# A change to a kernel

A Trainium2 kernel in raw Bass. Each change is traced through the code before it is run; then its result is given, and at the end why.

## The inputs

From the reference program:

~~~python
kernel_name = 'mk_seq_preln_d1_jaxref_r4_95ad8f'
~~~

The reference program's inputs, by name, type and shape:

~~~text
L0_attn_hidden_states: float32 [1, 2048, 512]
L0_attn_Wq: float32 [512, 512]
L0_attn_Wk: float32 [512, 512]
L0_attn_Wv: float32 [512, 512]
L0_attn_Wb: float32 [512, 8]
L0_attn_conv_q: float32 [512, 4]
L0_attn_conv_k: float32 [512, 4]
L0_attn_conv_v: float32 [512, 4]
L0_attn_norm_w: float32 [64]
L0_attn_Wo: float32 [512, 512]
L0_ffn_gate_w: float32 [16, 512]
L0_ffn_expert_up_w: float32 [16, 704, 512]
L0_ffn_expert_down_w: float32 [16, 512, 352]
L0_ffn_shared_up_w: float32 [1408, 512]
L0_ffn_shared_down_w: float32 [512, 704]
~~~

## The kernel

This version passes the check below. Parts that the changes do not touch are left out, as marked.

~~~python
from contextlib import ExitStack
import concourse.bass as bass
from concourse import mybir
F32 = mybir.dt.float32
I32 = mybir.dt.int32
ALU = mybir.AluOpType
ACT = mybir.ActivationFunctionType
AX = mybir.AxisListType
P = 128
T, D = 2048, 512
H, DH = 8, 64
NT = T // P
DC = D // P
# ... lines 14 to 16 left out
E = 16
LN_EPS, L2_EPS, RMS_EPS = 1e-5, 1e-6, 1e-5
I = 352
IC = [P, P, I - 2 * P]
UPW = DC * 2 * I
DNW = len(IC) * D
def load_expert(eng, buf, up, down, loaded):
    eng.dma_start(buf[:, 0:UPW].rearrange("p (c n) -> p c n", c=DC),
                  up.rearrange("(c p) n -> p c n", p=P)).then_inc(loaded, 16)
    eng.dma_start(buf[:, UPW:UPW + 2 * D].rearrange("p (c n) -> p c n", c=2),
                  down[0:2 * P, :].rearrange("(c p) n -> p c n", p=P)).then_inc(loaded, 16)
    eng.dma_start(buf[0:IC[2], UPW + 2 * D:UPW + DNW], down[2 * P:I, :]).then_inc(loaded, 16)
PAIRS = NT // 2
PW = 2 * P
C = 64
HB = C // 2
SLOTS = 6
FIRST, LAST = -8, NT + 3
KQ_RING, KT_RING, VH_RING, NP_RING, TT_RING, ACC_RING = 4, 7, 5, 6, 4, 6
# ... lines 36 to 42 stand in the diff
def attention(nc, es, x_d, wq_d, wk_d, wv_d, wb_d, cq_d, ck_d, cv_d, nw_d, wo_d, gw_d, wup_d, wdn_d, region, xall, wsh,
              s_wsh, lg, acc_d, x2n_d, xs_d):
    def sb(name, shape, dt=F32):
        return es.enter_context(nc.sbuf_tensor(name, shape, dt))
    def sem(name):
        return es.enter_context(nc.semaphore(name))
    def dram(name, shape):
        return nc.dram_tensor(name, shape, F32, kind="Internal").ap()
# ... lines 51 to 65 left out
    xnT = [carve(DC, PW) for _ in range(2)]
    acc = [carve(PW) for _ in range(ACC_RING)]
    vT = carve(DC, PW)
# ... lines 69 to 75 stand in the diff
    r1, nm1 = sb("r1", [P, 2]), sb("nm1", [P, 2])
    kq = [sb(f"kq{i}", [P, 2 * DC, PW]) for i in range(KQ_RING)]
    ktok = [sb(f"ktok{i}", [P, D]) for i in range(KT_RING)]
# ... lines 79 to 94 left out
    x2r, x2n = [sb(f"x2r{i}", [P, D]) for i in range(2)], [sb(f"x2n{i}", [P, D]) for i in range(2)]
# ... lines 96 to 99 left out
    def bank(name, n=1):
        return es.enter_context(nc.psum_tensor(name, [P, n, D], F32))
    pProj, pS, pT0, pT1, pG, pC = bank("pProj"), bank("pS"), bank("pT0"), bank("pT1"), bank("pG", 2), bank("pC", 2)
    s_xl, s_no, s_la, s_x2l, s_x2s, s_xns, s_xk = ([sem(f"{n}{i}") for i in range(2)] for n in (
        "x_loaded", "gram_stored", "gram_lanes", "x_again", "x2_stored", "x2n_stored", "x2n_kept"))
    s_tt = [sem(f"inverse_loaded{i}") for i in range(TT_RING)]
    s_w3 = [sem(f"proj_w_loaded{i}") for i in range(3)]
    (s_wload, s_wo, s_const, s_zero, s_init, s_S0, s_zS, s_wos, s_zeroed, s_vo, s_back) = (sem(n) for n in (
        "w_loaded", "wo_loaded", "consts", "zeros_ready", "tables_ready", "S_started", "S_psum_zero", "wo_scaled",
        "slots_zeroed", "inverse_stored", "x2n_back"))
    (s_st1, s_r1, s_xn, s_xTp, s_xnT, s_bp, s_th, s_proj, s_raw, s_halo, s_conv, s_silu, s_ktp, s_ktc, s_ksq, s_kss,
     s_qtp, s_qsq, s_qss, s_vtp, s_vh, s_coef, s_qe, s_G, s_N, s_Pp, s_PT, s_I, s_Wp, s_W, s_Xp, s_X, s_TT,
     s_Rp, s_R, s_Up, s_U, s_Op, s_O, s_Sp, s_S, s_osq, s_so, s_on, s_oTp, s_oT, s_yp, s_x2, s_st2, s_r2, s_x2n,
     s_x2Tp, s_x2g, s_lgp, s_lg, s_QS, c_dve, c_pool, c_conv) = (sem(n) for n in (
# ... lines 114 to 134 left out
    def cols(n, w=DH):
        return slice(n * w, n * w + w)
# ... lines 137 to 142 left out
    def two_banks(ps, rows=slice(0, P)):
# ... lines 144 to 151 left out
    def grid(buf, off, *dims):
        whole = buf[:, :] if len(buf.shape) == 2 else buf
        return bass.AP(whole.tensor, whole.offset + off, [list(whole.ap[0])] + [list(d) for d in dims])
    with nc.Block() as block:
        @block.sync
# ... lines 157 to 163 stand in the diff
                sp.dma_start(xin[t % 2][:, :], xv[t]).then_inc(s_xl[t % 2], 16)
            def store_gram(t):
                sp.wait_ge(s_N, t + 1)
# ... lines 167 to 179 left out
            def load_inverse(t):
                least(sp, s_Up, 2 * (t - TT_RING) + 2)
                for b in range(4):
# ... lines 183 to 186 left out
                    if b % 2 == 0:
                        sp.dma_start(block_rows(NP[t % NP_RING], b)[:, :, 0:HB],
                                     td_d[t // 4][lanes, :].rearrange("g (i k) -> i g k", k=HB))\
# ... lines 190 to 196 stand in the diff
            order = ((1, wk_d), (2, wv_d), (0, wq_d))
            sp.dma_start(w3[:, 1], wk_d.rearrange("(c p) n -> p c n", p=P)).then_inc(s_w3[1], 16)
            sp.dma_start(wb[:, :, :], wb_d.rearrange("(c p) n -> p c n", p=P)).then_inc(s_wload, 16)
# ... lines 200 to 209 left out
            for u in range(FIRST, LAST):
                even = u % 2 == 0
                for s in range(SLOTS):
# ... lines 213 to 229 left out
                    if s == 2 and tile_ok(u - 2):
                        v = u - 2
                        sp.wait_ge(s_x2n, v + 1)
# ... lines 233 to 239 stand in the diff
                        sp.dma_start(x2r[u % 2][:, :], xv[u]).then_inc(s_x2l[u % 2], 16)
                    if s >= 4 and u % 4 == 3 and tile_ok(u + 1):
# ... lines 242 to 248 left out
                    if u == 12 and s == 0:
                        sp.wait_ge(s_I, NT // 4)
                        sp.wait_ge(s_silu, 3 * DC * PAIRS)
                        sp.wait_ge(s_proj, 3 * DC * PAIRS)
                        sp.wait_ge(s_vtp, NT)
                        sp.wait_ge(s_xTp, NT)
                        for i in range(2):
# ... lines 256 to 262 stand in the diff
            assert zeroed[0] == NQ
            for par in range(2):
                sp.wait_ge(s_x2s[par], 16 * NT // 2)
                sp.wait_ge(s_xns[par], 16 * NT // 2)
            sp.wait_ge(s_back, 16)
            sp.wait_ge(s_zeroed, 16 * NQ)
        @block.gpsimd
        def _(pool):
            links = [0]
            def link(ins):
                ins.then_inc(c_pool, 1)
                links[0] += 1
                pool.wait_ge(c_pool, links[0])
            pool.memset(ident[:, :], 0.0).then_inc(s_const, 1)
            pool.memset(causal[:, :], 1.0).then_inc(s_const, 1)
            pool.memset(zeros[:, :], 0.0).then_inc(s_const, 1)
            pool.memset(nhalf[:, :], -0.5).then_inc(s_zero, 1)
            pool.memset(raw[:, :, 0:HALO], 0.0).then_inc(s_halo, 3)
            pool.wait_ge(s_const, 3)
            pool.affine_select(out=ident[:, :], in_=ident[:, :], compare_op=ALU.not_equal, fill=1.0,
                               base=0, pattern=[[-1, P]], channel_multiplier=1).then_inc(s_const, 1)
            for c in range(2):
                link(pool.affine_select(out=causal[cols(c, C), :], in_=causal[cols(c, C), :], compare_op=ALU.is_ge, fill=0.0,
                                        base=0, pattern=[[1, C]], channel_multiplier=-1))
            pool.memset(nhalf[:, :], -0.5).then_inc(s_const, 1)
            pool.wait_ge(s_const, 5)
            def rstd1(p):
# ... lines 290 to 294 left out
                pool.tensor_scalar(nm1[:, :], nm1[:, :], -1.0, None, ALU.mult).then_inc(s_r1, 1)
# ... lines 296 to 300 left out
            def coefs(p):
# ... lines 302 to 310 left out
                pool.tensor_tensor(sqk[p % 2][:, :], sk[:, :], rk[:, :], ALU.mult).then_inc(s_coef, 1)
                link(pool.tensor_tensor(hb[:, :], hb[:, :], rk[:, :], ALU.mult))
                pool.tensor_tensor(ng[p % 4][:, :], hb[:, :], rk[:, :], ALU.mult).then_inc(s_coef, 1)
            def q_coefs(p):
                pool.wait_ge(s_qss, 2 * p + 2)
                least(pool, s_on, 2 * p - 6)
                pool.tensor_scalar(qe[p % 4][:, :], ssq[:, :], L2_EPS, DH * RMS_EPS, ALU.add, ALU.mult).then_inc(s_qe, 1)
            def scale_inverse(t):
                pool.wait_ge(s_X, 2 * t + 2)
                pool.wait_ge(s_coef, 2 * (t // 2) + 2)
                pool.tensor_tensor(half_major(TT[t % TT_RING][:, :]), half_major(TT[t % TT_RING][:, :]),
                                   heads_of(ng[t // 2 % 4], t), ALU.mult).then_inc(s_TT, 1)
            def o_norm(t):
# ... lines 324 to 330 left out
                pool.tensor_tensor(o, o, ro[:, :].unsqueeze(2).to_broadcast([P, H, DH]), ALU.mult).then_inc(s_on, 1)
            def rstd2(t):
# ... lines 333 to 337 left out
                pool.tensor_scalar(nm2[:, :], nm2[:, :], -1.0, None, ALU.mult).then_inc(s_r2, 1)
# ... lines 339 to 360 left out
        def _(act):
            def make_xn(t):
                act.wait_ge(s_r1, t // 2 + 1)
                act.activation(xin[t % 2][:, :], xin[t % 2][:, :], ACT.Identity, bias=nm1[:, t % 2:t % 2 + 1],
                               scale=r1[:, t % 2:t % 2 + 1]).then_inc(s_xn, 1)
            def xnT_copy(t):
                p = t // 2
                act.wait_ge(s_xTp, t + 1)
                least(act, s_proj, 3 * DC * (p - 1))
                least(act, s_bp, p - 1)
                act.activation(xnT[p % 2][:, :, tok(t)], quads(pT0[:, 0, :]), ACT.Copy).then_inc(s_xnT, 1)
            def tanh(p):
                act.wait_ge(s_bp, p + 1)
                least(act, s_coef, 2 * p)
                act.activation(th[:, :], pT0[:, 0, 0:2 * H], ACT.Tanh, scale=0.5).then_inc(s_th, 1)
# ... lines 376 to 497 left out
        def _(pe):
            def turn(bank_, src, done):
# ... lines 500 to 584 left out
            def merge_x(t):
                pe.wait_ge(s_W, 2 * t + 2)
                for g in range(H):
                    for c in range(2):
                        up = slice(C * c, C * c + HB)
# ... lines 590 to 638 left out
            def out_proj(t):
# ... lines 640 to 644 left out
                mm.then_inc(s_yp, 1)
# ... lines 646 to 649 left out
            def gate(t):
# ... lines 651 to 653 left out
                for k in range(DC):
                    mm = pe.matmul(pT1[:, 0, 0:E], x2g[:, k, :], gw[:, k, :], start=(k == 0), stop=(k == DC - 1))
                mm.then_inc(s_lgp, 1)
# ... lines 657 to 663 stand in the diff
                even = u % 2 == 0
                pk = (u + 6) // 2
# ... lines 666 to 722 left out
        def _(dve):
            links, convs = [0], [0]
            def link(ins):
                ins.then_inc(c_dve, 1)
                links[0] += 1
            def linked():
                dve.wait_ge(c_dve, links[0])
            def ln1_stats(p):
                least(dve, s_r1, p)
                for i in range(2):
                    dve.wait_ge(s_xl[i], 16 * (p + 1))
# ... lines 734 to 737 left out
            def conv(g):
                dve.wait_ge(s_raw, 2 * (g + 2))
                for j in range(TAPS - 1):
                    if j:
                        dve.wait_ge(c_conv, convs[0])
                    for h in range(2):
                        i = (g + h) % (3 * DC)
                        at = DC * (1, 2, 0)[i // DC] + i % DC
                        ins = dve.scalar_tensor_tensor(out=acc[(g + h) % ACC_RING], in0=raw[:, at, j:j + PW],
                                                       scalar=cw[:, at, j:j + 1], in1=acc[(g + h) % ACC_RING],
                                                       op0=ALU.mult, op1=ALU.add)
                        if j < TAPS - 2:
                            ins.then_inc(c_conv, 1)
                            convs[0] += 1
                        else:
                            ins.then_inc(s_conv, 1)
            def k_sums(t):
                dve.wait_ge(s_ksq, t + 1)
                least(dve, s_coef, 2 * (t // 2))
                dve.tensor_reduce(sk[:, cols(t % 2, H)], by_head(sq[t % 2][:, :]), AX.X, ALU.add).then_inc(s_kss, 1)
            def q_sums(t):
                dve.wait_ge(s_qsq, t + 1)
                least(dve, s_qe, t // 2)
                dve.tensor_reduce(ssq[:, cols(t % 2, H)], by_head(sq[t % 2][:, :]), AX.X, ALU.add).then_inc(s_qss, 1)
# ... lines 762 to 915 left out
            for u in range(FIRST, LAST):
# ... lines 917 to 921 left out
                for s in range(SLOTS):
# ... lines 923 to 957 left out
                    if u == -3 and s == 1:
                        dve.wait_ge(s_wo, 4 * 16)
                        for c in range(DC):
                            dve.tensor_scalar(wo[:, c, :], wo[:, c, :], nw[:, 0:1], None, ALU.mult).then_inc(s_wos, 1)
G, TOPG, K = 4, 2, 4
NE = E + 2
# ... lines 964 to 970 stand in the diff
    def part(*shape):
        size = 1
        for n in shape:
            size *= n
        ap = scratch[:, used[0]:used[0] + size]
        used[0] += size
        return ap.rearrange("p (a b) -> p a b", b=shape[1]) if len(shape) == 2 else ap
    mx, sm = part(NT), part(NT)
    z, sc = part(NT, E), part(NT, E)
    gs, grank, gsel = part(NT, G), part(NT, G), part(NT, G)
    rank, cmp_, sel = part(NT, E), part(NT, E), part(NT, E)
    before, ones = part(P), part(P)
# ... lines 983 to 994 stand in the diff
        act.wait_ge(s_z, 1)
        act.activation(z[:, :, :], z[:, :, :], ACT.Exp).then_inc(s_e, 1)
    def route_pool(pool):
        pool.memset(before[:, :], 1.0).then_inc(s_k, 1)
# ... lines 999 to 1004 stand in the diff
    def route_pe(pe):
        pe.wait_ge(s_k, 4)
        pe.wait_ge(s_sel, 1)
        flat = sel[:, :, :].rearrange("p t e -> p (t e)")
        pe.matmul(pre[:, :], before[:, :], flat, start=True, stop=True).then_inc(s_cnt, 1)
        pe.matmul(tot[:, :], ones[:, :], flat, start=True, stop=True).then_inc(s_cnt, 1)
    def route_dve(dve, between):
        n, links = [0], [0]
        def link(ins):
            ins.then_inc(s_d, 1)
            n[0] += 1
            dve.wait_ge(s_d, n[0])
            links[0] += 1
            between(links[0])
        def ranks(dst, v, count):
            link(dve.memset(dst, 0.0))
            for j in range(count):
                one = v[:, :, j:j + 1]
                tmp = cmp_[:, :, 0:count]
                ins = dve.tensor_tensor(tmp[:, :, 0:j + 1], one.to_broadcast([P, NT, j + 1]),
                                        v[:, :, 0:j + 1], ALU.is_gt)
                if j + 1 < count:
                    ins.then_inc(s_d, 1)
                    n[0] += 1
                    ins = dve.tensor_tensor(tmp[:, :, j + 1:], one.to_broadcast([P, NT, count - 1 - j]),
# ... lines 1030 to 1033 left out
        dve.tensor_tensor(z[:, :, :], lg[:, :, :], over(mx[:, :], E), ALU.subtract).then_inc(s_z, 1)
# ... lines 1035 to 1048 left out
        dve.tensor_scalar(sel[:, :, :], rank[:, :, :], float(K), None, ALU.is_lt).then_inc(s_sel, 1)
# ... lines 1050 to 1063 left out
        link(dve.tensor_scalar(nt[:, :], nti[:, :], 1.0, None, ALU.max))
        link(dve.tensor_tensor_scan(tinc[:, :], one_e[:, :], nt[:, :], 0.0, ALU.mult, ALU.add))
        link(dve.tensor_copy(tiles_to[:, :], tinc[0:1, :]))
# ... lines 1067 to 1080 stand in the diff
                               tinc[0:1, :].unsqueeze(1).to_broadcast([1, NQ, E]), ALU.is_ge))
        link(dve.tensor_reduce(qf[:, :], qc[:, :, :], AX.X, ALU.add))
        link(dve.tensor_scalar(qf[:, :], qf[:, :], float(E - 1), None, ALU.min))
        link(dve.tensor_copy(qexp[:, :], qf[:, :]))
        link(dve.tensor_copy(q3[:, :], qf[:, :]))
        for m in range(NS, E, NS):
            link(dve.tensor_scalar(qc[:, :, 0], qf[:, :], float(m), -float(NS), ALU.is_ge, ALU.mult))
# ... lines 1088 to 1094 stand in the diff
    UNITS = 2 * len(IC)
    def sb(name, shape, dt=F32):
        return es.enter_context(nc.sbuf_tensor(name, shape, dt))
    def sem(name):
        return es.enter_context(nc.semaphore(name))
# ... lines 1100 to 1108 stand in the diff
    xs = [sb(f"xs{i}", [P, D]) for i in range(2)]
    xsT = [sb(f"xsT{i}", [P, DC, P]) for i in range(2)]
# ... lines 1111 to 1142 stand in the diff
        return wsh[part][:, UPW + D * c:UPW + D * (c + 1)]
    def sdown(j):
        return pD[1 + j % SD]
    def run_slots(eng, body):
        body(0, 0)
        body(1, 1)
        with eng.Fori(1, (NQ - 3) // 2) as pair:
            body(2 * pair, 0)
            body(2 * pair + 1, 1)
        body(NQ - 3, 0)
        body(NQ - 2, 1)
        body(NQ - 1, 0)
        body(NQ, 1)
    def first(q):
        return isinstance(q, int) and q == 0
    def last(q):
        return isinstance(q, int) and q >= NQ - 1
    def end(q):
        return isinstance(q, int) and q == NQ
# ... lines 1162 to 1195 stand in the diff
            pool.memset(ident[:, :], 0.0).then_inc(s_id, 1)
# ... lines 1197 to 1229 stand in the diff
                for i in range(TPG):
                    act.wait_ge(s_xgp, TPG * gr + i + 1)
                    if gr >= 2:
                        act.wait_ge(s_sup, UNITS * (gr - 1))
                    act.activation(xg[gr % 2][:, :, P * i:P * i + P],
                                   pD[i][:, :].rearrange("p (c n) -> p c n", c=DC), ACT.Copy).then_inc(s_xg, 1)
# ... lines 1236 to 1241 left out
            def shared(stages):
                for stage, gr in stages:
                    if stage == "turn":
# ... lines 1245 to 1258 stand in the diff
                    act.activation(g[:, :], pG[0][:, 0:I], ACT.Silu).then_inc(s_g, 1)
                if not first(q):
                    act.wait_ge(s_aTp, q)
                    wait_pos(act, s_yp, q - 1)
# ... lines 1263 to 1282 stand in the diff
                    wait_pos(dve, s_sdn, TPG * gr)
                dve.wait_ge(s_ssg, u + 1)
                dve.tensor_tensor(sa[0:m, c, :], ssg[u % 2][0:m, :], pU[u % 2][0:m, :], ALU.mult)\
                   .then_inc(s_sa, 1)
            def accumulate(gr, i):
                j = TPG * gr + i
# ... lines 1289 to 1307 stand in the diff
                    if n < UNITS:
                        gated(gr, n)
# ... lines 1310 to 1316 stand in the diff
                            continue
                        if stage == "down":
# ... lines 1319 to 1351 stand in the diff
                        mm.then_inc(s_xgp, 1)
                def up(gr):
                    pe.wait_ge(s_xg, TPG * (gr + 1))
                    for j in range(UNITS):
                        part, c = divmod(j, len(IC))
                        u, m = UNITS * gr + j, IC[c]
                        wait_pos(pe, s_sa, u - 1)
                        for p, off in ((pG[u % 2], 0), (pU[u % 2], I)):
                            for k in range(DC):
                                mm = pe.matmul(p[0:m, :], wup(part, k)[:, off + P * c:off + P * c + m],
                                               xg[gr % 2][:, k, :], start=(k == 0), stop=(k == DC - 1))
# ... lines 1363 to 1369 stand in the diff
                            part, c = divmod(j, len(IC))
                            m = IC[c]
                            mm = pe.matmul(sdown(TPG * gr + i)[:, :], sa[0:m, j, P * i:P * i + P],
                                           wdn(part, c)[0:m, :], start=(j == 0), stop=(j == UNITS - 1))
                        mm.then_inc(s_sdn, 1)
                for stage, gr in stages:
                    if stage == "turn":
                        turn(gr)
                    elif stage == "up":
                        up(gr)
                    elif stage == "down":
                        down(gr)
# ... lines 1382 to 1396 stand in the diff
                    pe.wait_ge(s_xT, q + 1)
                    pe.wait_ge(s_w, expert * 48 + 48)
                    wait_pos(pe, s_g, q)
                    for k in range(DC):
                        mm = pe.matmul(pG[0][:, 0:I], xsT[par][:, k, :], w[:, bass.ds(slot, 1), 2 * I * k:2 * I * k + I],
                                       start=(k == 0), stop=(k == DC - 1))
                    mm.then_inc(s_gp, 1)
                if not first(q):
                    before = pe.value_load(qslot[0:1, bass.ds(q - 1, 1)], min_val=0, max_val=NS - 1)
                    down = w[:, bass.ds(before, 1), :]
                    pe.wait_ge(s_a, q)
                    wait_pos(pe, s_aT, 2 * (q - 1))
# ... lines 1409 to 1416 stand in the diff
                        mm = pe.matmul(pU[0][:, 0:I], xsT[par][:, k, :],
                                       w[:, bass.ds(slot, 1), 2 * I * k + I:2 * I * (k + 1)],
                                       start=(k == 0), stop=(k == DC - 1))
                    mm.then_inc(s_up, 1)
                if not first(q):
                    pe.wait_ge(s_aT, 2 * q)
                    wait_pos(pe, s_y, q - 1)
                    for c in range(3):
                        m = IC[c]
                        mm = pe.matmul(pYq[:, :], aT[0:m, c, :], down[0:m, :, UPW + D * c:UPW + D * (c + 1)],
                                       start=(c == 0), stop=(c == 2))
                    mm.then_inc(s_yp, 1)
# ... lines 1429 to 1460 stand in the diff
    import numpy as np
    import concourse.bacc as bacc
    from concourse.bass_utils import run_bass_kernel_spmd
    nc = bacc.Bacc("TRN2", target_bir_lowering=False, num_devices=1)
    laid = {n: np.asarray(inputs[n]) for n in _INS}
    laid['gate_T'] = np.asarray(inputs['L0_ffn_gate_w']).T
# ... lines 1467 to 1473 stand in the diff
        a = np.ascontiguousarray(a)
        arrays[f"in_{n}"] = a
        args.append(nc.dram_tensor(f"in_{n}", a.shape, mybir.dt.from_np(a.dtype), kind="ExternalInput").ap())
# ... lines 1477 to 1480 left out
~~~

## The check

Each version is built for the chip and then run in the instruction-level simulator with its race detector on. The run must end, and the outputs must be finite and agree with the reference within bounds. A version can fail by a data race, a semaphore race, a deadlock, NaN or inf, wrong values, a read of memory that it has not written, or a refusal by the build. The simulator fills memory that was never written with NaN and refuses most reads of bytes that still belong to an earlier tile.

## Change 1, to the kernel above

~~~diff
--- before.py
+++ after.py
@@ -36,7 +36,10 @@
 KEEP = 10
 FRONT_W = DC * D * 3 + 3 * DC * (HALO + PW) + 2 * D + 2 * DC * PW + ACC_RING * PW + DC * PW + 2 * HB * HB
 SHARED_W = 2 * (UPW + DNW)
-assert SHARED_W + NT * D <= FRONT_W
+RW = D + E + 4
+FRONT_W = max(FRONT_W, SHARED_W + NT * RW)
+B = 32
+BLOCKS = P // B
 def least(eng, sem, n):
     if n > 0:
         eng.wait_ge(sem, n)
@@ -69,7 +72,7 @@
     LA = [carve(HB * HB) for _ in range(2)]
     assert taken[0] <= FRONT_W
     ident, causal = sb("ident", [P, P]), sb("causal", [P, C])
-    zeros, nhalf = sb("zeros", [P, P]), sb("nhalf", [P, 16])
+    zeros, nhalf = sb("zeros", [P, RW // DC]), sb("nhalf", [P, 16])
     wb, cw, nw = sb("wb", [P, DC, H]), sb("cw", [P, 3 * DC, TAPS]), sb("nw", [P, 1])
     wo, gw = sb("wo", [P, DC, D]), sb("gw", [P, DC, E])
     st1, mv1 = sb("st1", [P, 2, 6]), sb("mv1", [P, 2, 2])
@@ -157,7 +160,7 @@
         def _(sp):
             xv = x_d.rearrange("b (t p) d -> (b t) p d", p=P)
             av, nv = acc_d.rearrange("(t p) d -> t p d", p=P), x2n_d.rearrange("(t p) d -> t p d", p=P)
-            rows = xs_d.rearrange("(q p) (c n) -> q p c n", p=P, n=P)
+            rows = xs_d.rearrange("(q p) (c n) -> q p c n", p=P, c=DC)
             zeroed = [0]
             def load_x(t):
                 least(sp, s_xTp, t - 1)
@@ -190,7 +193,7 @@
                             .then_inc(s_tt[t % TT_RING], 16)
             def zero_rows():
                 if zeroed[0] < NQ:
-                    sp.dma_start(rows[zeroed[0]], zeros[:, :].unsqueeze(1).to_broadcast([P, DC, P])).then_inc(s_zeroed, 16)
+                    sp.dma_start(rows[zeroed[0]], zeros[:, :].unsqueeze(1).to_broadcast([P, DC, RW // DC])).then_inc(s_zeroed, 16)
                     zeroed[0] += 1
             load_x(0)
             load_x(1)
@@ -233,7 +236,7 @@
                         if v < KEEP:
                             sp.dma_start(nv[v], x2n[v % 2][:, :]).then_inc(s_xns[v % 2], 16)
                         else:
-                            sp.dma_start(xall[:, v, :], x2n[v % 2][:, :]).then_inc(s_xns[v % 2], 16)
+                            sp.dma_start(xall[:, v, 0:D], x2n[v % 2][:, :]).then_inc(s_xns[v % 2], 16)
                     if s == 3 and tile_ok(u):
                         least(sp, s_x2n, u - 1)
                         least(sp, s_x2s[u % 2], 16 * (u // 2))
@@ -256,7 +259,7 @@
                             load_expert(sp, wsh[i], wup_d[E + i], wdn_d[E + i], s_wsh)
                         for par in range(2):
                             sp.wait_ge(s_xns[par], 16 * KEEP // 2)
-                        sp.dma_start(xall[:, 0:KEEP, :], x2n_d.rearrange("(t p) d -> p t d", p=P)[:, 0:KEEP, :])\
+                        sp.dma_start(xall[:, 0:KEEP, 0:D], x2n_d.rearrange("(t p) d -> p t d", p=P)[:, 0:KEEP, :])\
                             .then_inc(s_back, 16)
                     if u >= -4:
                         zero_rows()
@@ -657,7 +660,7 @@
             pe.wait_ge(s_const, 5)
             pe.wait_ge(s_S0, 1)
             for i in range(2):
-                mm = pe.matmul(pS[:, 0, cols(i, P)], zeros[:, :], zeros[:, :], start=(i == 0), stop=False,
+                mm = pe.matmul(pS[:, 0, cols(i, P)], zeros[:, 0:P], zeros[:, 0:P], start=(i == 0), stop=False,
                                skip_group_check=True)
             mm.then_inc(s_zS, 1)
             for u in range(FIRST, LAST):
@@ -964,7 +967,7 @@
 NQ = K * T // P + E - 1
 assert NQ % 2 == 1
 NS = 3
-def routing(nc, es, counts, scratch, lg, wsel, pos, qslot, qexp, tiles_to, s_pos, s_routed):
+def routing(nc, es, counts, scratch, lg, xall, pos, qslot, qexp, tiles_to, s_pos, s_read, s_routed):
     def sb(name, shape, dt=F32):
         return es.enter_context(nc.sbuf_tensor(name, shape, dt))
     used = [0]
@@ -983,12 +986,14 @@
     cnt, seg, inc = part(E, NT), part(E, NT), part(E, NT)
     nti = sb("nti", [P, E], I32)
     nt, one_e, tinc, posf = part(E), part(E), part(E), part(NT, E)
-    pj = part(NT, K)
+    pj, ids = part(NT, K), part(NT)
+    idi = sb("idi", [P, NT], I32)
     qi, qc = sb("qi", [1, NQ]), sb("qc", [1, NQ, E])
     qf, q3 = sb("qf", [1, NQ]), sb("q3", [1, NQ])
     pre, tot = counts[:, 0:NT * E], counts[:, NT * E:2 * NT * E]
     s_z, s_e, s_d, s_k, s_sel, s_cnt = (es.enter_context(nc.semaphore(n)) for n in (
         "z_ready", "exp_done", "route_chain", "route_consts", "sel_ready", "counts_psum"))
+    s_id2 = es.enter_context(nc.semaphore("row_ids"))
     def over(ap, n):
         return ap.unsqueeze(2).to_broadcast([P, NT, n])
     def route_act(act):
@@ -999,6 +1004,8 @@
         pool.memset(ones[:, :], 1.0).then_inc(s_k, 1)
         pool.iota(qi[:, :], pattern=[[1, NQ]], base=0, channel_multiplier=0,
                   allow_small_or_imprecise_dtypes=True).then_inc(s_k, 1)
+        pool.iota(idi[:, :], pattern=[[-P, NT]], base=T, channel_multiplier=-1,
+                  allow_small_or_imprecise_dtypes=True).then_inc(s_id2, 1)
         pool.wait_ge(s_k, 3)
         pool.affine_select(out=before[:, :], in_=before[:, :], compare_op=ALU.is_gt, fill=0.0,
                            base=0, pattern=[[1, P]], channel_multiplier=-1).then_inc(s_k, 1)
@@ -1067,14 +1074,17 @@
         link(dve.tensor_tensor(nt[:, :], tinc[:, :], nt[:, :], ALU.subtract))
         link(dve.scalar_tensor_tensor(out=cnt[:, :, :], in0=nt[:, :].unsqueeze(2).to_broadcast([P, E, NT]),
                                       scalar=float(P), in1=cnt[:, :, :], op0=ALU.mult, op1=ALU.add))
-        link(dve.tensor_tensor(posf[:, :, :], pre[:, :].rearrange("p (t e) -> p t e", e=E),
-                               cnt[:, :, :].rearrange("p e t -> p t e"), ALU.add))
+        dve.tensor_tensor(posf[:, :, :], pre[:, :].rearrange("p (t e) -> p t e", e=E),
+                          cnt[:, :, :].rearrange("p e t -> p t e"), ALU.add).then_inc(s_read, 1)
+        dve.wait_ge(s_read, 1)
         for j in range(K):
             link(dve.tensor_scalar(sel[:, :, :], rank[:, :, :], float(j), None, ALU.is_equal))
             link(dve.tensor_tensor(cmp_[:, :, :], sel[:, :, :], posf[:, :, :], ALU.mult))
             link(dve.tensor_reduce(pj[:, :, j], cmp_[:, :, :], AX.X, ALU.add))
-            link(dve.tensor_tensor(cmp_[:, :, :], sel[:, :, :], sc[:, :, :], ALU.mult))
-            link(dve.tensor_reduce(wsel[:, :, j], cmp_[:, :, :], AX.X, ALU.add))
+        dve.wait_ge(s_id2, 1)
+        link(dve.tensor_copy(ids[:, :], idi[:, :]))
+        dve.tensor_copy(xall[:, :, D:D + E], sc[:, :, :]).then_inc(s_pos, 1)
+        dve.tensor_copy(xall[:, :, D + E:RW], ids[:, :].unsqueeze(2).to_broadcast([P, NT, RW - D - E])).then_inc(s_pos, 1)
         dve.tensor_copy(pos[:, :, :], pj[:, :, :]).then_inc(s_pos, 1)
         dve.wait_ge(s_k, 4)
         link(dve.tensor_tensor(qc[:, :, :], qi[:, :].unsqueeze(2).to_broadcast([1, NQ, E]),
@@ -1088,7 +1098,7 @@
             link(dve.tensor_tensor(q3[:, :], q3[:, :], qc[:, :, 0], ALU.add))
         dve.tensor_copy(qslot[:, :], q3[:, :]).then_inc(s_routed, 1)
     return route_act, route_pool, route_pe, route_dve
-def experts(nc, es, wup_d, wdn_d, xs_d, ys_d, acc_d, xall, lg, wsel, pos, qslot, qexp, tiles_to, wsh, s_wsh, out):
+def experts(nc, es, wup_d, wdn_d, xs_d, acc_d, xall, lg, pos, qslot, qexp, tiles_to, wsh, s_wsh, out):
     N = 512
     NG = T // N
     TPG = N // P
@@ -1100,9 +1110,6 @@
     w = sb("w", [P, NS, UPW + DNW])
     ident = sb("ident2", [P, P])
     acc = sb("acc_all", [P, NT, D])
-    gath = [w[:, i, 0:K * D].rearrange("p (k d) -> p k d", d=D) for i in range(2)]\
-        + [xall[:, K * i:K * (i + 1), :] for i in range(2)]
-    NB = len(gath)
     xg = [sb(f"xg{i}", [P, DC, N]) for i in range(2)]
     ssg = [sb(f"ssg{i}", [P, N]) for i in range(2)]
     sa = sb("sa", [P, UNITS, N])
@@ -1111,32 +1118,29 @@
     g, a = sb("g", [P, I]), sb("a", [P, I])
     aT = sb("aT", [P, len(IC), P])
     y = [sb(f"y{i}", [P, D]) for i in range(2)]
+    mt = [sb(f"mt{i}", [P, RW - D]) for i in range(2)]
+    wq, ix = [sb(f"wq{i}", [P, 1]) for i in range(2)], [sb(f"ix{i}", [P, 1], I32) for i in range(2)]
     def bank(n):
         return es.enter_context(nc.psum_tensor(n, [P, N], F32))
     pG, pU = [bank(f"pG{i}") for i in range(2)], [bank(f"pU{i}") for i in range(2)]
     pD = [bank(f"pD{i}") for i in range(TPG)]
-    pX, pA, pYq = pD[0], pD[1], pD[2]
+    pA, pYq = pD[1], pD[2]
     s_w, s_accl, s_id = sem("weights_loaded"), sem("acc_loaded"), sem("ident_ready")
     s_xgp, s_xg = sem("group_turned_psum"), sem("group_turned")
     s_scat = sem("rows_scattered")
-    s_xl, s_ys = [sem(f"slots_loaded{i}") for i in range(2)], [sem(f"slots_stored{i}") for i in range(2)]
-    s_xTp, s_xT, s_gp, s_g, s_up, s_a, s_aTp, s_aT, s_yp, s_y = (sem(n) for n in (
-        "slotsT_psum", "slotsT_ready", "gate_psum", "gate_silu", "up_psum", "gated_ready", "gatedT_psum",
+    s_xl, s_ml = [sem(f"slots_loaded{i}") for i in range(2)], [sem(f"slot_meta{i}") for i in range(2)]
+    s_add, s_ex, s_base = sem("rows_added"), sem("meta_taken"), sem("base_stored")
+    s_xT, s_gp, s_g, s_up, s_a, s_aTp, s_aT, s_yp, s_y = (sem(n) for n in (
+        "slotsT_ready", "gate_psum", "gate_silu", "up_psum", "gated_ready", "gatedT_psum",
         "gatedT_ready", "y_psum2", "y_ready"))
     s_sup, s_ssg, s_sa, s_sdn, s_sacc = (sem(n) for n in (
         "shared_up_psum", "shared_silu", "shared_gated", "shared_down_psum", "shared_added"))
-    s_gath = [sem(f"rows_gathered{i}") for i in range(NB)]
-    s_comb, s_cch, s_out = sem("combined"), sem("combine_chain"), sem("out_stored")
-    COMBINE_AT = {"up": 1, "down": 1}
     SD = 3
     EVENTS = UNITS + TPG
-    FRONT_AT = (16, 22, 28, 34, 40, 46, 62, 67, 72, 77, 82, 86, 91, 95, 99, 103)
-    front, tail = range(0, NG - 1), range(NG - 1, NG)
-    FRONT = (("turn", 0), ("turn", 1), ("up", 0), ("counts", 0), ("down", 0), ("up", 1), ("turn", 2), ("down", 1),
-             ("up", 2), ("down", 2))
-    TAIL = (("turn", 3), ("up", 3), ("down", 3))
+    FRONT_AT = (16, 22, 28, 34, 40, 46, 60, 63, 66, 69, 72, 75, 78, 81, 84, 87)
+    FRONT = (("turn", 0), ("turn", 1), ("up", 0), ("counts", 0), ("down", 0), ("turn", 2), ("up", 1), ("down", 1),
+             ("turn", 3), ("up", 2), ("down", 2), ("up", 3), ("down", 3))
     assert NG == 4
-    DNF = TPG * len(front)
     def wup(part, k):
         return wsh[part][:, 2 * I * k:2 * I * (k + 1)]
     def wdn(part, c):
@@ -1162,34 +1166,35 @@
     def wait_pos(eng, s, value):
         if not (isinstance(value, int) and value <= 0):
             eng.wait_ge(s, value)
-    s_pos, s_routed = sem("pos_ready"), sem("routed")
-    route_act, route_pool, route_pe, route_dve = routing(nc, es, pD[0], w[:, 2], lg, wsel, pos, qslot, qexp, tiles_to,
-                                                         s_pos, s_routed)
+    s_pos, s_read, s_routed = sem("pos_ready"), sem("counts_read"), sem("routed")
+    route_act, route_pool, route_pe, route_dve = routing(nc, es, pD[0], w[:, 2], lg, xall, pos, qslot, qexp, tiles_to,
+                                                         s_pos, s_read, s_routed)
     with nc.Block() as block:
         @block.sync
         def _(sp):
-            xv = xs_d.rearrange("(q p) d -> q p d", p=P)
-            yv = ys_d.rearrange("(q p) d -> q p d", p=P)
             for i in range(NG):
                 sp.dma_start(acc[:, TPG * i:TPG * i + TPG, :], acc_d.rearrange("(t p) d -> p t d", p=P)
                              [:, TPG * i:TPG * i + TPG, :]).then_inc(s_accl, 16)
                 sp.wait_ge(s_accl, 16 * (i + 1))
-            sp.wait_ge(s_scat, 16 * NT * K)
-            for q in range(2):
-                sp.dma_start(xs[q][:, :], xv[q]).then_inc(s_xl[q], 16)
-            def body(q, par):
-                if not (isinstance(q, int) and q >= NQ - 2):
-                    sp.wait_ge(s_xTp, q + 1)
-                    sp.dma_start(xs[par][:, :], xv[q + 2]).then_inc(s_xl[par], 16)
-                if not first(q):
-                    sp.wait_ge(s_y, q)
-                    sp.dma_start(yv[q - 1], y[1 - par][:, :]).then_inc(s_ys[1 - par], 16)
-            run_slots(sp, body)
+            for s in range(2):
+                load_expert(sp, w[:, s], wup_d[s], wdn_d[s], s_w)
+                sp.wait_ge(s_w, 48 * (s + 1))
             ov = out.rearrange("b (t p) d -> p (b t) d", p=P)
-            for i in range(0, NT, 2):
-                sp.wait_ge(s_comb, i + 2)
-                sp.dma_start(ov[:, i:i + 2, :], acc[:, i:i + 2, :]).then_inc(s_out, 16)
-            sp.wait_ge(s_out, 16 * NT // 2)
+            for gr in range(NG):
+                if gr == 2:
+                    sp.wait_ge(s_routed, 1)
+                    load_expert(sp, w[:, 2], wup_d[2], wdn_d[2], s_w)
+                sp.wait_ge(s_sacc, TPG * (gr + 1))
+                sp.dma_start(ov[:, TPG * gr:TPG * gr + TPG, :], acc[:, TPG * gr:TPG * gr + TPG, :]).then_inc(s_base, 16)
+            for s in range(NS, E):
+                sp.wait_ge(s_w, 48 * s)
+                done = sp.value_load(tiles_to[0:1, s - NS:s - NS + 1], min_val=1, max_val=NQ)
+                sp.wait_ge(s_yp, done)
+                sp.nop(nofuse=True)
+                sp.wait_ge(s_id, 2)
+                load_expert(sp, w[:, s % NS], wup_d[s], wdn_d[s], s_w)
+            sp.wait_ge(s_base, 16 * NG)
+            sp.wait_ge(s_add, 16 * NQ)
         @block.gpsimd
         def _(pool):
             route_pool(pool)
@@ -1197,33 +1202,26 @@
             pool.wait_ge(s_id, 1)
             pool.affine_select(out=ident[:, :], in_=ident[:, :], compare_op=ALU.not_equal, fill=1.0,
                                base=0, pattern=[[-1, P]], channel_multiplier=1).then_inc(s_id, 1)
-            load_expert(pool, w[:, 0], wup_d[0], wdn_d[0], s_w)
-            pool.wait_ge(s_pos, 1)
+            pool.wait_ge(s_pos, 3)
             for i in range(NT):
                 for j in range(K):
                     pool.indirect_dma_start(out=xs_d[:, :], out_offset=bass.IndirectOffsetOnAxis(
                         ap=pos[:, i, j:j + 1], axis=0), in_=xall[:, i, :], in_offset=None).then_inc(s_scat, 16)
-            for s in range(1, E):
-                pool.wait_ge(s_w, 48 * s)
-                if s == NS - 1:
-                    pool.wait_ge(s_routed, 1)
-                if s < NS:
-                    load_expert(pool, w[:, s], wup_d[s], wdn_d[s], s_w)
-                    continue
-                done = pool.value_load(tiles_to[0:1, s - NS:s - NS + 1], min_val=1, max_val=NQ)
-                pool.wait_ge(s_yp, done)
+            pool.wait_ge(s_base, 16 * NG)
+            flat = out.rearrange("b t d -> (b t) d")
+            def body(q, par):
+                if first(q):
+                    return
+                pool.wait_ge(s_y, q)
+                pool.wait_ge(s_ex, q)
+                if not (isinstance(q, int) and q < 2):
+                    pool.wait_ge(s_add, (q - 1) * 16)
                 pool.nop(nofuse=True)
                 pool.wait_ge(s_id, 2)
-                load_expert(pool, w[:, s % NS], wup_d[s], wdn_d[s], s_w)
-            for par in range(2):
-                pool.wait_ge(s_ys[par], 16 * ((NQ + 1 - par) // 2))
-            for i in range(NT):
-                if i >= NB:
-                    pool.wait_ge(s_comb, i - NB + 1)
-                for j in range(K):
-                    pool.indirect_dma_start(out=gath[i % NB][:, j, :], out_offset=None, in_=ys_d[:, :],
-                                            in_offset=bass.IndirectOffsetOnAxis(ap=pos[:, i, j:j + 1], axis=0))\
-                        .then_inc(s_gath[i % NB], 16)
+                pool.indirect_dma_start(out=flat, out_offset=bass.IndirectOffsetOnAxis(ap=ix[1 - par][:, 0:1], axis=0),
+                                        in_=y[1 - par][:, :], in_offset=None, bounds_check=T - 1, oob_is_err=False,
+                                        compute_op=ALU.add).then_inc(s_add, 16)
+            run_slots(pool, body)
         @block.scalar
         def _(act):
             def turned(gr):
@@ -1245,14 +1243,28 @@
                         turned(gr)
                     elif stage == "up":
                         silu(gr)
-            def turned_rows(q, par):
-                act.wait_ge(s_xTp, q + 1)
-                wait_pos(act, s_up, q - 1)
-                act.activation(xsT[par][:, :, :], pX[:, :].rearrange("p (c n) -> p c n", c=DC), ACT.Copy)\
-                   .then_inc(s_xT, 1)
+            xv = xs_d.rearrange("(q a i) c -> q i a c", a=BLOCKS, i=B)
+            mv = xs_d.rearrange("(q p) c -> q p c", p=P)
+            def load_rows(q, par):
+                if not (isinstance(q, int) and q < 2):
+                    act.wait_ge(s_xT, q - 1)
+                for b in range(BLOCKS):
+                    act.dma_start(xs[par][B * b:B * b + B, :].rearrange("p (a c) -> p a c", a=BLOCKS),
+                                  xv[q][:, :, P * b:P * b + P]).then_inc(s_xl[par], 16)
+            def load_meta(q, par):
+                if not (isinstance(q, int) and q < 2):
+                    act.wait_ge(s_ex, q - 1)
+                act.dma_start(mt[par][:, :], mv[q][:, D:RW]).then_inc(s_ml[par], 16)
             def body(q, par):
                 if first(q):
-                    turned_rows(0, 0)
+                    act.wait_ge(s_scat, 16 * NT * K)
+                    load_rows(0, 0)
+                    load_meta(0, 0)
+                    load_rows(1, 1)
+                if not (isinstance(q, int) and q >= NQ - 2):
+                    load_rows(q + 2, par)
+                if not last(q):
+                    load_meta(q + 1, 1 - par)
                 if not end(q):
                     act.wait_ge(s_gp, q + 1)
                     wait_pos(act, s_a, q)
@@ -1263,20 +1275,17 @@
                     act.activation(aT[:, 0:2, :], pA[:, 0:2 * P].rearrange("p (c n) -> p c n", c=2), ACT.Copy)\
                        .then_inc(s_aT, 1)
                     act.activation(aT[0:IC[2], 2, :], pA[0:IC[2], 2 * P:3 * P], ACT.Copy).then_inc(s_aT, 1)
-                if not last(q):
-                    turned_rows(q + 1, 1 - par)
                 if not first(q):
                     act.wait_ge(s_yp, q)
+                    act.wait_ge(s_ex, q)
                     if not (isinstance(q, int) and q < 3):
-                        act.wait_ge(s_ys[1 - par], (q - 1 - (1 - par)) * 8)
-                    act.activation(y[1 - par][:, :], pYq[:, :], ACT.Copy).then_inc(s_y, 1)
+                        act.wait_ge(s_add, (q - 2) * 16)
+                    act.activation(y[1 - par][:, :], pYq[:, :], ACT.Copy, scale=wq[1 - par][:, 0:1]).then_inc(s_y, 1)
             route_act(act)
             shared(FRONT)
             run_slots(act, body)
-            shared(TAIL)
         @block.vector
         def _(dve):
-            comb = [0]
             def gated(gr, c):
                 u, m = UNITS * gr + c, IC[c % len(IC)]
                 if c == 0:
@@ -1289,19 +1298,6 @@
                 dve.wait_ge(s_sdn, j + 1)
                 dve.wait_ge(s_accl, 16 * (gr + 1))
                 dve.tensor_tensor(acc[:, j, :], acc[:, j, :], sdown(j)[:, :], ALU.add).then_inc(s_sacc, 1)
-            def combine(i):
-                dve.wait_ge(s_gath[i % NB], 16 * K * (i // NB + 1))
-                dve.wait_ge(s_sacc, i + 1)
-                for j in range(K):
-                    ins = dve.scalar_tensor_tensor(out=acc[:, i, :], in0=gath[i % NB][:, j, :],
-                                                   scalar=wsel[:, i, j:j + 1], in1=acc[:, i, :],
-                                                   op0=ALU.mult, op1=ALU.add)
-                    if j < K - 1:
-                        comb[0] += 1
-                        ins.then_inc(s_cch, 1)
-                        dve.wait_ge(s_cch, comb[0])
-                    else:
-                        ins.then_inc(s_comb, 1)
             def front_between(links):
                 if links in FRONT_AT:
                     gr, n = divmod(FRONT_AT.index(links), EVENTS)
@@ -1310,7 +1306,6 @@
                     else:
                         accumulate(gr, n - UNITS)
             def shared(stages):
-                combined = 0
                 for stage, gr in stages:
                     for n in range({"up": UNITS, "down": TPG}.get(stage, 0)):
                         if EVENTS * gr + n + (UNITS if stage == "down" else 0) < len(FRONT_AT):
@@ -1319,33 +1314,43 @@
                             accumulate(gr, n)
                         else:
                             gated(gr, n)
-                        if stages is TAIL:
-                            for _ in range(COMBINE_AT[stage]):
-                                combine(combined)
-                                combined += 1
-                if stages is TAIL:
-                    for i in range(combined, NT):
-                        combine(i)
+            def turn_rows(q, par):
+                dve.wait_ge(s_xl[par], (q - par) * 32 + 64)
+                wait_pos(dve, s_up, q - 1)
+                dve.transpose(xsT[par][:, :, :].rearrange("p k (a i) -> p a k i", a=BLOCKS),
+                              xs[par][:, :].rearrange("p (a k j) -> p a k j", a=BLOCKS, k=DC)).then_inc(s_xT, 1)
+            def take_meta(q, par):
+                expert = dve.value_load(qexp[0:1, bass.ds(q, 1)], min_val=0, max_val=E - 1)
+                dve.wait_ge(s_ml[par], (q - par) * 8 + 16)
+                if not (isinstance(q, int) and q < 2):
+                    dve.wait_ge(s_y, q - 1)
+                    dve.wait_ge(s_add, (q - 1) * 16)
+                dve.tensor_copy(wq[par][:, :], mt[par][:, bass.ds(expert, 1)])
+                dve.tensor_scalar(ix[par][:, :], mt[par][:, E:E + 1], -1.0, float(T), ALU.mult, ALU.add).then_inc(s_ex, 1)
             def body(q, par):
+                if first(q):
+                    turn_rows(0, 0)
+                if not last(q):
+                    turn_rows(q + 1, 1 - par)
                 if not end(q):
                     dve.wait_ge(s_g, q + 1)
                     dve.wait_ge(s_up, q + 1)
                     wait_pos(dve, s_aTp, q)
                     dve.tensor_tensor(a[:, :], g[:, :], pU[0][:, 0:I], ALU.mult).then_inc(s_a, 1)
+                    take_meta(q, par)
             route_dve(dve, front_between)
             shared(FRONT)
+            dve.wait_ge(s_routed, 1)
             run_slots(dve, body)
-            shared(TAIL)
         @block.tensor
         def _(pe):
             def shared(stages):
-                groups = front if stages is FRONT else tail
                 def turn(gr):
                     for i in range(TPG):
                         wait_pos(pe, s_xg, TPG * (gr - 1) + i + 1)
                         if i == 0 and gr == 2:
-                            pe.wait_ge(s_pos, 1)
-                        wait_pos(pe, s_sacc, TPG * (gr - 1) if gr < tail[0] else DNF)
+                            pe.wait_ge(s_read, 1)
+                        wait_pos(pe, s_sacc, TPG * (gr - 1))
                         for c in range(DC):
                             mm = pe.transpose(pD[i][:, c * P:(c + 1) * P], xall[:, TPG * gr + i, c * P:(c + 1) * P],
                                               ident[:, :])
@@ -1363,7 +1368,7 @@
                         mm.then_inc(s_sup, 1)
                 def down(gr):
                     pe.wait_ge(s_sa, UNITS * (gr + 1))
-                    pe.wait_ge(s_xg, TPG * (gr + 1 if gr == groups[-1] else gr + 2))
+                    pe.wait_ge(s_xg, TPG * min(gr + 2, NG))
                     for i in range(TPG):
                         wait_pos(pe, s_sacc, TPG * gr + i + 1 - SD)
                         for j in range(UNITS):
@@ -1382,15 +1387,7 @@
                     else:
                         pe.wait_ge(s_xg, TPG * 2)
                         route_pe(pe)
-            def turn_rows(q, par):
-                pe.wait_ge(s_xl[par], (q - par) * 8 + 16)
-                wait_pos(pe, s_xT, q)
-                for c in range(DC):
-                    mm = pe.transpose(pX[:, c * P:(c + 1) * P], xs[par][:, c * P:(c + 1) * P], ident[:, :])
-                mm.then_inc(s_xTp, 1)
             def body(q, par):
-                if first(q):
-                    turn_rows(0, 0)
                 if not end(q):
                     slot = pe.value_load(qslot[0:1, bass.ds(q, 1)], min_val=0, max_val=NS - 1)
                     expert = pe.value_load(qexp[0:1, bass.ds(q, 1)], min_val=0, max_val=E - 1)
@@ -1409,8 +1406,6 @@
                     for c in range(3):
                         mm = pe.transpose(pA[0:IC[c], c * P:(c + 1) * P], a[:, P * c:P * c + IC[c]], ident[:, :])
                     mm.then_inc(s_aTp, 1)
-                if not last(q):
-                    turn_rows(q + 1, 1 - par)
                 if not end(q):
                     wait_pos(pe, s_a, q)
                     for k in range(DC):
@@ -1429,32 +1424,28 @@
             pe.wait_ge(s_wsh, 96)
             pe.wait_ge(s_id, 2)
             shared(FRONT)
-            pe.wait_ge(s_sacc, DNF)
+            pe.wait_ge(s_sacc, NT)
             pe.wait_ge(s_routed, 1)
             run_slots(pe, body)
-            pe.wait_ge(s_y, NQ)
-            shared(TAIL)
 def program(nc, x, wq, wk, wv, wb, cq, ck, cv, nw, wo, gw, wup, wdn, out):
     with ExitStack() as es:
         lg = es.enter_context(nc.sbuf_tensor("lg", [P, NT, E], F32))
-        wsel = es.enter_context(nc.sbuf_tensor("wsel", [P, NT, K], F32))
         pos = es.enter_context(nc.sbuf_tensor("pos", [P, NT, K], I32))
         qslot = es.enter_context(nc.sbuf_tensor("qslot", [1, NQ], I32))
         qexp = es.enter_context(nc.sbuf_tensor("qexp", [1, NQ], I32))
         tiles_to = es.enter_context(nc.sbuf_tensor("tiles_to", [1, E], I32))
-        xs_d = nc.dram_tensor("slot_rows", (NQ * P, D), F32, kind="Internal").ap()
+        xs_d = nc.dram_tensor("slot_rows", (NQ * P, RW), F32, kind="Internal").ap()
         region = es.enter_context(nc.sbuf_tensor("front_region", [P, FRONT_W], F32))
         wsh = [region[:, (UPW + DNW) * i:(UPW + DNW) * (i + 1)] for i in range(2)]
-        xall = region[:, SHARED_W:SHARED_W + NT * D].rearrange("p (t d) -> p t d", d=D)
+        xall = region[:, SHARED_W:SHARED_W + NT * RW].rearrange("p (t d) -> p t d", d=RW)
         s_wsh = es.enter_context(nc.semaphore("shared_w_loaded"))
         x2n_d = nc.dram_tensor("x2_normed", (T, D), F32, kind="Internal").ap()
         acc_d = nc.dram_tensor("partial_sums", (T, D), F32, kind="Internal").ap()
-        ys_d = nc.dram_tensor("slot_results", (NQ * P, D), F32, kind="Internal").ap()
         with ExitStack() as inner:
             attention(nc, inner, x, wq, wk, wv, wb, cq, ck, cv, nw, wo, gw, wup, wdn, region, xall, wsh, s_wsh, lg, acc_d,
                       x2n_d, xs_d)
         with ExitStack() as inner:
-            experts(nc, inner, wup, wdn, xs_d, ys_d, acc_d, xall, lg, wsel, pos, qslot, qexp, tiles_to, wsh, s_wsh, out)
+            experts(nc, inner, wup, wdn, xs_d, acc_d, xall, lg, pos, qslot, qexp, tiles_to, wsh, s_wsh, out)
 _INS = ['L0_attn_hidden_states', 'L0_attn_Wq', 'L0_attn_Wk', 'L0_attn_Wv', 'L0_attn_Wb', 'L0_attn_conv_q',
         'L0_attn_conv_k', 'L0_attn_conv_v', 'L0_attn_norm_w', 'L0_attn_Wo']
 def kernel(**inputs):
@@ -1467,7 +1458,8 @@
     up, down = np.asarray(inputs['L0_ffn_expert_up_w']), np.asarray(inputs['L0_ffn_expert_down_w'])
     sup, sdown = np.asarray(inputs['L0_ffn_shared_up_w']), np.asarray(inputs['L0_ffn_shared_down_w'])
     halves = sup.reshape(2, 2, I, D).transpose(1, 0, 2, 3).reshape(2, 2 * I, D)
-    laid['up_T'] = np.concatenate([up, halves]).transpose(0, 2, 1)
+    turned = np.arange(D).reshape(BLOCKS, DC, B).transpose(1, 0, 2).reshape(D)
+    laid['up_T'] = np.concatenate([up[:, :, turned], halves]).transpose(0, 2, 1)
     laid['down_T'] = np.concatenate([down.transpose(0, 2, 1), sdown.T.reshape(2, I, D)])
     arrays, args = {}, []
     for n, a in laid.items():
~~~

### Trace

1. The hunks in order.
 - Constants: RW = 512+16+4 = 532, FRONT_W becomes a max, B = 32, BLOCKS = 4.
 - `zeros` is [P, 133]; the `rows` view and `zero_rows` use 4 x 133; the S matmul uses `zeros[:, 0:P]`.
 - `xall` stores are cut to 0:D.
 - Routing: `wsel` gone; `ids`, `idi`, `s_id2`, `s_read` added; scores and ids go to `xall[:, :, D:RW]`; `s_pos` reaches 3.
 - Experts: `gath`, `ys_d`, `combine` and the TAIL are gone; `mt`, `wq`, `ix`, `s_ml`, `s_add`, `s_ex`, `s_base` are new; FRONT and FRONT_AT are changed.
 - SP loads experts and stores the base; Pool scatters, then adds rows into `out`; ACT loads rows and meta; DVE transposes and takes meta.
 - PE loses `turn_rows`; `down` waits on `min(gr + 2, NG)`; the host permutes `up`.

2. Row contents. `zero_rows` writes 4*133 = 532 columns of every slot row, all zero. `idi` = T - 128t - p, from 2048 down to 1. `ix` = -value + 2048 gives the token row; a padding row gives 2048. With `bounds_check=T - 1, oob_is_err=False` that row is skipped. All 4 id columns and 16 score columns of `xall` are written before `s_pos` reaches 3, and Pool waits for 3. `sc` is the same operand the removed `wsel` reduction used, so column `expert` is the right weight.

3. Does the transpose match the weights? `load_rows` places row 32a+i, feature 128b+c, at partition 32b+i, column 128a+c. With c = 32k+j, the 32x32 block transpose puts it at partition 32b+j, `xsT[:, k, 32a+i]`. PE contracts chunk k, partition 32b+j, against weight row 128k+32b+j. `turned` there is 128b+32k+j: equal. The shared experts stay unpermuted and use PE transposes. The Trainium skill page on VectorE says that DVE transposes only 32x32 blocks, which is what this layout uses. Input and output have three free dims, both in SBUF.

4. Space in the expert phase, in floats: region max(FRONT_W, 8704+8512 = 17216); lg, pos, qslot, qexp, tiles_to 494; ident2 128; w 13056; acc 8192; xg 4096; ssg 1024; sa 3072; xs and xsT 2048; g and a 704; aT 384; y 1024; mt, wq, ix 44; nti and idi 32; qi, qc, qf, q3 1501. With region 17216 the sum is 53015, or 212060 B. Rounding small tensors up to 32 B adds about 164, giving 212224 B. The SBUF skill page leaves about 208 KiB = 212992 B. It fits by under 1 KiB. HALO is left out; at 3 the old FRONT_W is 16932, so 17216 holds. The attention total cannot be formed; it grows by about 1.2 KB.

5. Routing scratch `w[:, 2]`: the known parts total near 2.9K of 4352 floats. SP loads expert 2 after `sp.wait_ge(s_routed, 1)`, DVE's last routing op. Loads 0 and 1 touch other slots. No overlap.

6. FRONT order. Could DVE at link 72, `gated(1, 0)`, wait on PE `up(1)`, which now follows `turn(2)` and its `s_read` wait? That closes only if posf is issued before link 72's callback. Lines 1035-1048 and 1050-1063 are left out, so the count is not fully printed. A bound: the old FRONT_AT fired up to link 103 and the old code has 20+15 links after posf, so posf was link 68 or later. New posf follows at least 67 links. Link 72 falls just beyond that; event 69 before it needs only `down(0)`. A small overshoot would deadlock, but the printed lines do not show one. The new total is at least 95, so event 87 is reached.

7. PSUM through the front. `turn(2)` waits `s_sacc` 4 and `s_read` 1, so pD[0] (counts) and pD[1..3] are read out. `down(1)` waits `s_xg` 12, `down(2)` and `down(3)` 16: turned banks are copied first. `turn(3)` waits `s_sacc` 8. ACT `turned(3)` waits `s_sup` 12, from `up(1)`, already issued. PE enters the slots after `s_sacc` 16, so pG, pU and pD are free.

8. Row loads. NQ = 79; loop pairs 1..37 give q 2..75, then 76..79. `s_xl` gains 64 per load: waits are 64, 64, 128, 128 for q = 0..3, always the full total. `load_rows(q)` waits `s_xT` q-1, i.e. transpose q-2 is finished. The last load is slot 78, at q = 76. `s_ml` waits are 16, 16, 32. `load_meta(q)` waits `s_ex` q-1. No two loads on one semaphore can satisfy each other's wait.

9. Slot cycle. `turn_rows(q+1)` waits `s_up` q, so `xsT` of slot q-1 is free. PE gate q needs `s_xT` q+1, produced in DVE body q-1. ACT at q = 0 waits `s_xT` 1 for slot 2, after issuing loads 0 and 1. DVE `take_meta(q)` waits `s_y` q-1 and adds 0..q-2, all produced by bodies up to q-1. At q = 40: `s_y` 39 and `s_add` 624, from Pool body 39. At q = 79 DVE does nothing; ACT and Pool finish slot 78. No cycle.

10. Is `wq` published? `tensor_copy(wq)` has no increment; the following `tensor_scalar` raises `s_ex`. The ordering needed is completion of the earlier DVE op before the later one's. The skill pages call DVE strict FIFO and say the next op does not start until the pipe empties, but warn that the DRAIN is no visibility fence for a same-engine read-after-write. No DVE op reads `wq`; ACT reads it after `s_ex`, raised when the later op completes. This leans safe, with some residue, since most other DVE writes here carry their own increment.

11. Adds into `out`. Pool waits `s_base` 64 = all four base stores, each after its `s_sacc`. Before adding slot q-1 it waits `s_add` (q-1)*16, all earlier adds. The DMA page warns that accumulates to the same bytes lose writes and that indices must be unique in one DMA. A slot holds one expert, so a token appears once; padding is skipped. The add issues from Pool, as accumulate demands. `y` is rewritten only after `s_add` (q-2)*16, which includes slot q-3. SP ends on `s_add` 1264.

12. Expert loads on SP. For s = 3, `s_w` 144 comes from expert 2, loaded after routing. Later loads wait `s_yp >= done`, as Pool did. The base stores ahead of them in SP order need only the front, which needs none of these experts. Closed.

13. Weighing. The riskiest new access is the accumulate into `out`, closed by `pool.wait_ge(s_base, 16 * NG)` and the `s_add` wait. Residual risks, in order: link 72 against posf, the tight SBUF total, and the unincremented `wq` write. None is shown to fail; the forecast is a pass.

Verdict before the run: it passes the check (chance of passing: 77 in 100).

### Result

The version passed the check. It also gave the right result on a Trainium2 chip.

## Why change 1 passed

A near version deadlocked:

~~~text
DeadlockException: Deadlock detected!
simulate(): machine quiescent with 5 timeline(s) still parked — deadlock:
  Core 0: PE waits for DVE, DVE waits for PE.
  The program has branches, so an instruction said to be still to come may never run.
  Core 0: PE is stuck at I-9589 (EventSemaphore, just before kernel.py:1377): shared_gated (Sem216) is 10 and must be >= 12. DVE I-9126 (TensorTensor, kernel.py:1294) would add 1, but comes 9 instructions after I-9113, where DVE is stuck; 11 more instructions would add to it.
[cut]
~~~

From that version to this one:

~~~diff
--- before.py
+++ after.py
@@ -1138,5 +1138,5 @@
     SD = 3
     EVENTS = UNITS + TPG
-    FRONT_AT = (16, 22, 28, 34, 40, 46, 62, 67, 72, 77, 82, 86, 91, 95, 99, 103)
+    FRONT_AT = (16, 22, 28, 34, 40, 46, 60, 63, 66, 69, 72, 75, 78, 81, 84, 87)
     FRONT = (("turn", 0), ("turn", 1), ("up", 0), ("counts", 0), ("down", 0), ("turn", 2), ("up", 1), ("down", 1),
              ("turn", 3), ("up", 2), ("down", 2), ("up", 3), ("down", 3))
~~~

The fragile place is `FRONT_AT`. DVE issues front events only when `if links in FRONT_AT` matches a routing link, and `shared(FRONT)` then skips every event whose index is below `len(FRONT_AT)`. An entry above the last link is therefore never issued. That rule comes from the code.

The change cuts the routing chain: posf is no longer a link (-1), two links per `j` go (-8), the `ids` copy adds one. That is 8 fewer.

In the near version 95 fires but 99 and 103 do not. `s_sa` holds 6 from group 0 plus 4 from group 1: the message's 10. PE's wait for 12 fits `pe.wait_ge(s_sa, UNITS * (gr + 1))` in `down(1)`. DVE likely stands in `accumulate(1, 0)`, waiting on `s_sdn` from `down(1)`. The pending increments are 1 + 11 = 12, exactly `gated` for groups 2 and 3, so `gated(1, 4)` and `gated(1, 5)` are not among them.

Hence the new chain has 95 to 98 links. The last entry, 87, fires.

The lower side holds too. 28 links follow posf, so 67 to 70 precede it. Event 10, `gated(1, 0)` at 72, needs `up(1)`, now behind `turn(2)` and its `pe.wait_ge(s_read, 1)`. It comes after posf has raised `s_read`.

The trace in hindsight. The forecast was right. Step 6 decided it: it bounded posf from below and found that the chain reaches 87. Recounted, the old code has 20 + 15 = 35 links after posf, so posf was link 68 or later (103 - 35); the new chain has at least 103 - 8 = 95 links. The step rested on left-out lines and on the old table having fired in full. The near run supports both and adds the upper limit of 98, which makes 72 safe.

One figure in step 4 is false: the attention total grows by about 0.9 KB (at HALO 3), not 1.2 KB, because `wsel`, 64 floats allocated in `program` before the attention, is gone too. The conclusion does not depend on it.

Step 4's rounding of small tensors was a guess, and the attention total was not formed; the build settles that both fit. Step 10 left the `wq` write open. The checker accepted it and one chip run was correct, but that run does not prove the order on every schedule.

To carry over. When a change adds or removes links in a chain whose link numbers trigger other work, recount the chain: the last trigger must not exceed the total, and each trigger must come after the increments that its work waits for through the other engine.
